# A change to a kernel

A Trainium2 kernel in raw Bass. Each change is traced through the code before it is run; then its result is given, and at the end why.

## The inputs

From the reference program:

~~~python
kernel_name = 'mk_adaln_ffn_d2_seqx_r8_6e1f3c'
~~~

The reference program's inputs, by name, type and shape:

~~~text
x: float32 [4, 256, 128]
cond_1024: float32 [4, 128]
L0_cond_Wxz: float32 [128, 128]
L0_cond_bxz: float32 [128]
L0_cond_Whz: float32 [128, 128]
L0_cond_bhz: float32 [128]
L0_cond_Wxr: float32 [128, 128]
L0_cond_bxr: float32 [128]
L0_cond_Whr: float32 [128, 128]
L0_cond_bhr: float32 [128]
L0_cond_Wxh: float32 [128, 128]
L0_cond_bxh: float32 [128]
L0_cond_Whh: float32 [128, 128]
L0_cond_bhh: float32 [128]
L0_cond_Whq: float32 [128, 128]
L0_cond_bhq: float32 [128]
L0_ffn_Wg: float32 [128, 8]
L0_ffn_W1: float32 [8, 128, 512]
L0_ffn_b1: float32 [8, 512]
L0_ffn_W2: float32 [8, 512, 128]
L0_ffn_b2: float32 [8, 128]
L1_cond_conv_b: float32 [128]
L1_cond_Wp: float32 [128, 128]
L1_cond_bp: float32 [128]
L1_cond_Ws: float32 [128, 64]
L1_cond_bs: float32 [64]
L1_cond_A_log: float32 [64]
L1_cond_dt_log: float32 [64]
L1_cond_Wo: float32 [64, 128]
L1_cond_bo: float32 [128]
L1_ffn_router_w: float32 [7, 128]
L1_ffn_routing_bias: float32 [7]
L1_ffn_sw1: float32 [352, 128]
L1_ffn_sw2: float32 [128, 352]
L1_ffn_sw3: float32 [352, 128]
L1_ffn_ew1: float32 [7, 352, 128]
L1_ffn_ew2: float32 [7, 128, 352]
L1_ffn_ew3: float32 [7, 352, 128]
~~~

## The kernel

This version passes the check below. Parts that the changes do not touch are left out, as marked.

~~~python
from contextlib import ExitStack
import concourse.bass as bass
from concourse import mybir
F32 = mybir.dt.float32
BF16 = mybir.dt.bfloat16
U32 = mybir.dt.uint32
ALU = mybir.AluOpType
ACT = mybir.ActivationFunctionType
AX_X = mybir.AxisListType.X
P = 128
B, T, D = 4, 256, 128
STEPS = 32
BLOCKS = T // STEPS
SLOTS = BLOCKS + 1
E0, H0 = 8, 512
HC = H0 // P
CAP = 269
NS = 64
KCONV = 4
E1, I1 = 8, 352
WARM_A, WARM_B = 480, 480
WARM_FIRST = 512
IC = (128, 128, 96)
TILES = B * T // P
GRP = 512
MPG = GRP // P
def adaln_ffn_kernel(nc, a, out):
    with ExitStack() as ctx:
        def sb(name, shape, dt=F32):
            return ctx.enter_context(nc.sbuf_tensor(name, shape, dt))
        def psum(name):
            return ctx.enter_context(nc.psum_tensor(name, [P, 512], F32))
        def sem(name):
            return ctx.enter_context(nc.semaphore(name))
# ... lines 35 to 37 left out
        qbias = sb("qbias", [P, 1])
        h0 = sb("h0", [P, B])
        consts = sb("consts", [P, 4, P])
        iota8 = sb("iota8", [P, 8])
        wg = sb("wg", [P, E0])
        w1 = sb("w1", [P, E0, H0])
        b1 = sb("b1", [P, E0, HC])
        w2 = sb("w2", [P, E0, HC, D])
        b2 = sb("b2", [BLOCKS * E0, BLOCKS, D])
        ident, m_before, m_same, m_below = (consts[:, k, :] for k in range(4))
# ... lines 48 to 51 left out
        G = sb("G", [P, B, STEPS])
# ... lines 53 to 61 left out
        warm = sb("warm", [P, 512], BF16)
# ... lines 63 to 69 left out
        oh = [sb("oh%d" % k, [P, SLOTS, E0]) for k in range(2)]
        cnt = sb("cnt", [P, SLOTS, E0])
        A = [sb("A%d" % k, [P, SLOTS, D]) for k in range(2)]
# ... lines 73 to 97 left out
        U = sb("U", [P, GRP])
        S = sb("S", [P, GRP])
        Yg = sb("Yg", [P, GRP])
        xc = sb("xc", [P, B * T])
        rw = sb("rw", [P, 7])
        rb = sb("rb", [1, 7])
        v1 = sb("v1", [P, E1, I1])
        v3 = sb("v3", [P, E1, I1])
        v2a = sb("v2a", [P, E1, 2, D])
        v2b = sb("v2b", [IC[2], E1, D])
        prob = sb("prob", [P, TILES, 8])
        pr_e = sb("pr_e", [P, TILES, 7])
        ptop = sb("ptop", [P, TILES, 8])
        pidx = sb("pidx", [P, TILES, 8], U32)
        pidf = sb("pidf", [P, TILES])
        pw = sb("pw", [P, TILES])
        ptw = sb("ptw", [P, TILES])
        prt = sb("prt", [P, TILES])
        psel = sb("psel", [P, TILES])
        wt = sb("wt", [P, TILES, 8])
        sg = sb("sg", [P, 2, GRP])
        hh = sb("hh", [P, 2, 3, GRP])
        acc = sb("acc", [P, TILES, D])
        bank = [psum("bank%d" % k) for k in range(8)]
        pre = [bank[g][:, 0:P].rearrange("p (b t) -> p b t", b=B) for g in range(3)]
        ps_h = [bank[3 + k][:, :].rearrange("p (c t) -> p c t", c=HC) for k in range(2)]
        ps_y = bank[5][:, 0:D]
        ps_misc = bank[6]
        ps_warm = bank[7][:, :]
        in_gru, in_moe, in_rec, in_l1 = sem("in_gru"), sem("in_moe"), sem("in_rec"), sem("in_l1")
        pool_set = sem("pool_set")
# ... lines 129 to 141 left out
        xc_ps, xc_done = sem("xc_ps"), sem("xc_done")
        rl_ps, rt, e_act = sem("rl_ps"), sem("rt"), sem("e_act")
        res_ps, res_done = sem("res_ps"), sem("res_done")
        g1_ps, g3_ps, silu_done, hh_done, out_ps, acc2 = (sem("g1_ps"), sem("g3_ps"), sem("silu_done"),
                                                         sem("hh_done"), sem("out_ps"), sem("acc2"))
        stored = sem("stored")
        def up_cnt(s, e):
            return 8 * (s - 1) + e + 2
        def gelu_cnt(s, e):
            return 8 * (s - 1) + e + 3
        def down_cnt(s, e):
            return 8 * (s - 1) + e + 4
        N_ROUTE = 6
        N_GRU_IN, N_MOE_IN, N_REC_IN, N_L1_IN = 7, 6, 8, 5
        block = ctx.enter_context(nc.Block())
        @block.sync
        def _(sp):
            for dst, src in ((x_sb[:, 0:BLOCKS * P], "xT"), (gw[:, :, :], "gw"), (gbias[:, :, :], "gbias"),
                             (qbias[:, :], "qbias"), (h0[:, :], "h0"), (consts[:, :, :], "consts"),
                             (alog[:, :], "alog")):
                sp.dma_start(dst, a[src]).then_inc(in_gru, 16)
            for dst, src in ((wg[:, :], "wg"), (w1[:, :, :], "w1"), (b1[:, :, :], "b1"), (w2[:, :, :, :], "w2"),
                             (b2[:, :, :], "b2"), (iota8[:, :], "iota8")):
                sp.dma_start(dst, a[src]).then_inc(in_moe, 16)
            for dst, src in ((wp[:, :], "wp"), (ws[:, :], "ws"), (wo[:, :], "wo"), (cb[:, :], "cb"),
                             (bpb[:, :], "bpb"), (bs[:, :], "bs"), (bo[:, :], "bo"), (rw[:, :], "rw")):
                sp.dma_start(dst, a[src]).then_inc(in_rec, 16)
            for dst, src in ((rb[:, :], "rb"), (v1[:, :, :], "v1"), (v3[:, :, :], "v3"),
                             (v2a[:, :, :, :], "v2a"), (v2b[:, :, :], "v2b")):
                sp.dma_start(dst, a[src]).then_inc(in_l1, 16)
            for g in range(2):
                sp.wait_ge(acc2, E1 * MPG * (g + 1))
                sp.dma_start(out[g * GRP:(g + 1) * GRP, :].rearrange("(m p) d -> p m d", p=P),
                             acc[:, g * MPG:(g + 1) * MPG, :]).then_inc(stored, 16)
            sp.wait_ge(stored, 32)
        @block.gpsimd
        def _(pool):
            nc.gpsimd.memset(xp[:, :, BLOCKS * P:], 0.0)
            nc.gpsimd.memset(ones_row[:, :], 1.0)
            nc.gpsimd.memset(warm[:, :], 1.0)
            nc.gpsimd.memset(x1p[:, :, 0:KCONV - 1], 0.0)
            nc.gpsimd.memset(hT[0][:, :, :], 0.0)
            nc.gpsimd.memset(hT[1][:, :, :], 0.0).then_inc(gelu_done, 1)
            nc.gpsimd.memset(oh[0][:, 0, :], 0.0)
            nc.gpsimd.memset(oh[1][:, 0, :], 0.0)
            nc.gpsimd.memset(A[0][:, 0, :], 0.0)
            nc.gpsimd.memset(A[1][:, 0, :], 0.0).then_inc(down_ps, 1)
            nc.gpsimd.memset(prob[:, :, :], -1.0)
            nc.gpsimd.memset(pref[:, 0:2, :], 0.0).then_inc(pool_set, 1)
        @block.tensor
        def _(pe):
            def mm(o, lhsT, rhs, start=False, stop=False):
                return nc.tensor.matmul(o, lhsT, rhs, start=start, stop=stop, skip_group_check=True)
            def keep_warm(n):
                mm(ps_warm[:, 0:n], warm[:, 0:P], warm[:, 0:n], start=True, stop=True)
            def x_products(i):
                if i >= 1:
                    pe.wait_ge(xp_done, i)
                for g in range(3):
                    last = mm(ps_misc[:, g * P:(g + 1) * P], gw[:, g, :], x_sb[:, i * P:(i + 1) * P],
                              start=(g == 0), stop=True)
                last.then_inc(xp_ps, 1)
            def inject(g, i):
                return mm(bank[g][:, 0:P], ident, xp[:, g, bass.ds(i * P, P)], start=True)
            def y_product(i):
                pe.wait_ge(g_rdy, i * STEPS + 1)
                mm(ps_misc[:, 0:P], wq_g, G[:, :, :].rearrange("p b t -> p (b t)"), start=True, stop=True)\
                    .then_inc(yt_ps, 1)
            def router_product(s):
                pe.wait_ge(yt_done, s)
                mm(ps_misc[:, 0:E0], yT[:, :], wg[:, :], start=True, stop=True).then_inc(lg_ps, 1)
            def up(s, e, c):
                if c == 0:
                    pe.wait_ge(gelu_done, gelu_cnt(s, e - 2))
                    if e == 0:
                        pe.wait_ge(yt_done, s)
                m = mm(ps_h[e % 2][:, c, :], w1[:, e, c * P:(c + 1) * P], yT[:, :], start=(c == 0), stop=True)
                if c == HC - 1:
                    m.then_inc(up_ps, 1)
            def down(s, e, c):
                if c == 0:
                    pe.wait_ge(gelu_done, gelu_cnt(s, e))
                    pe.wait_ge(acc_done, down_cnt(s, e - 1))
                m = mm(ps_y, hT[e % 2][:, c, :], w2[:, e, c, :], start=(c == 0), stop=(c == HC - 1))
                if c == HC - 1:
                    m.then_inc(down_ps, 1)
# ... lines 228 to 237 left out
            def first_side(i, t, half):
                keep_warm(WARM_FIRST)
                if half == 1 and t % 4 == 1 and t // 4 + 1 < BLOCKS:
                    x_products(t // 4 + 1)
# ... lines 242 to 283 left out
            def positions():
                pe.wait_ge(pref_done, BLOCKS)
                o = ps_misc[:, 0:BLOCKS * E0]
                mm(o, m_before, cnt[:, 1:, :], start=True)
                mm(o, m_same, pref[:, 1:SLOTS, :])
                mm(o, m_below, pref[:, SLOTS:SLOTS + 1, :].to_broadcast([P, BLOCKS, E0]), stop=True).then_inc(pos_ps, 1)
# ... lines 290 to 316 left out
            x1_product(BLOCKS - 1)
            pe.wait_ge(in_rec, 16 * N_REC_IN)
            pe.wait_ge(conv_step, 8)
            def project(o, w, source):
                for g in range(2):
                    last = mm(o[NS * g:NS * (g + 1), :], w, source(g), start=True, stop=True)
                return last
            project(bank[2], wp[:, NS:], lambda g: conv[:, 2 * g:2 * g + 2, :]).then_inc(cproj_ps, 1)
            project(bank[3], wp[:, 0:NS], lambda g: conv[:, 2 * g:2 * g + 2, :]).then_inc(bproj_ps, 1)
            project(bank[4], ws[:, :], lambda g: x1p[:, 2 * g:2 * g + 2, KCONV - 1:]).then_inc(u_ps, 1)
            pe.wait_ge(in_l1, 16 * N_L1_IN)
            for m in range(TILES):
                b, h = m // 2, m % 2
                last = mm(bank[6 + m // 4][:, (m % 4) * P:(m % 4 + 1) * P],
                          x1p[:, b, KCONV - 1 + h * P:KCONV - 1 + (h + 1) * P], ident, start=(m % 4 == 0), stop=True)
            last.then_inc(res_ps, 1)
            for g in range(2):
                if g == 0:
                    pe.wait_ge(rec, 6)
                rows = slice(NS * g, NS * (g + 1))
                mm(bank[g][:, :], wo[rows, :], Yg[rows, :], start=True, stop=True).then_inc(xc_ps, 1)
            pe.wait_ge(xc_done, 2)
            for m in range(TILES):
                o = bank[4][:, m * 7:(m + 1) * 7]
                mm(o, xc[:, m * P:(m + 1) * P], rw[:, :], start=(m == 0))
                last = mm(o, ones_row[:, :], rb[:, :], stop=True)
            last.then_inc(rl_ps, 1)
            def ups(g, e, c):
                k = (g * E1 + e) * 3 + c
                n = IC[c]
                cols = slice(c * P, c * P + n)
                rhs = xc[:, g * GRP:(g + 1) * GRP]
                if k >= 2:
                    pe.wait_ge(hh_done, k - 1)
                if k < 1:
                    pe.wait_ge(xc_done, 2)
                mm(bank[k % 2 * 2][0:n, :], v1[:, e, cols], rhs, start=True, stop=True).then_inc(g1_ps, 1)
                mm(bank[k % 2 * 2 + 1][0:n, :], v3[:, e, cols], rhs, start=True, stop=True).then_inc(g3_ps, 1)
            def outs(g, e):
                q = g * E1 + e
                pe.wait_ge(hh_done, 3 * q + 3)
                if q < 2:
                    pe.wait_ge(res_done, 2)
                else:
                    pe.wait_ge(acc2, MPG * (q - 1))
                for m in range(MPG):
                    o = bank[6 + q % 2][:, m * P:(m + 1) * P]
                    for c in range(3):
                        w = v2a[:, e, c, :] if c < 2 else v2b[:, e, :]
                        last = mm(o, hh[0:IC[c], q % 2, c, m * P:(m + 1) * P], w,
                                  start=(m == 0 and c == 0), stop=(c == 2))
                last.then_inc(out_ps, 1)
            for q in range(2 * E1 + 1):
                if q < 2 * E1:
                    for c in range(3):
                        ups(q // E1, q % E1, c)
                if q >= 1:
                    outs((q - 1) // E1, (q - 1) % E1)
        @block.scalar
        def _(act):
            nc.scalar.preload_act_table_set("natural_log_exp_and_others")
            act.wait_ge(in_gru, 16 * N_GRU_IN)
            nc.scalar.activation(sp_t[:, :], alog[:, :], ACT.Abs).then_inc(dec_act, 1)
            act.wait_ge(dec_act, 1)
            nc.scalar.activation(sp_t[:, :], sp_t[:, :], ACT.Exp, scale=-1.0).then_inc(dec_act, 1)
            act.wait_ge(dec_act, 2)
            nc.scalar.activation(sp_t[:, :], sp_t[:, :], ACT.Ln, bias=1.0).then_inc(dec_act, 1)
            nc.scalar.activation(sp_r[:, :], alog[:, :], ACT.Relu).then_inc(dec_act, 1)
            nc.scalar.preload_act_table_set("gelu_apprx_tanh_and_others")
            def xp_evac(g, k):
                o = nc.scalar.activation(xp[:, g, k * P:(k + 1) * P], ps_misc[:, g * P:(g + 1) * P], ACT.Identity,
                                         bias=gb[:, g:g + 1])
                if g == 2:
                    o.then_inc(xp_done, 1)
            def gelu(s, e, c):
                if c == 0:
                    act.wait_ge(up_ps, up_cnt(s, e))
                    act.wait_ge(down_ps, down_cnt(s, e - 2))
                g = nc.scalar.activation(hT[e % 2][:, c, :], ps_h[e % 2][:, c, :], ACT.Gelu_apprx_tanh,
                                         bias=b1[:, e, c:c + 1])
                if c == HC - 1:
                    g.then_inc(gelu_done, 1)
            def gap_tanh(s):
                act.wait_ge(route, N_ROUTE * (s - 1) + 2)
                nc.scalar.activation(tgap[:, :], gap[:, :], ACT.Tanh, scale=0.5).then_inc(gap_act, 1)
            act.wait_ge(gbias_sum, 1)
            act.wait_ge(xp_ps, 1)
            for g in range(3):
                xp_evac(g, 0)
            def side(i, t):
                e = t // 4 - 1
                gelu(i if e >= 0 else i - 1, e % E0, t % 4)
            def late_side(i, t):
                if t == 8:
                    gap_tanh(i)
            def first_side(i, t):
                k = t // 4 + 1
                if t % 4 == 3 and k < BLOCKS:
                    act.wait_ge(xp_ps, k + 1)
                    for g in range(3):
                        xp_evac(g, k)
            def gru_block(i, side, late_side):
                for t in range(STEPS):
# ... lines 420 to 424 left out
                    nc.scalar.activation(tz[:, :], pre[1][:, :, t], ACT.Tanh, scale=0.5).then_inc(z_act, 1)
                    act.wait_ge(h_pre, n + 1)
                    nc.scalar.activation(ht[:, :], pre[2][:, :, t], ACT.Tanh).then_inc(h_act, 1)
                    late_side(i, t)
            gru_block(0, first_side, lambda i, t: None)
            act.wait_ge(in_moe, 16 * N_MOE_IN)
            act.wait_ge(pool_set, 1)
            with act.Fori(1, BLOCKS) as i:
                gru_block(i, side, late_side)
            for c in range(HC):
                gelu(SLOTS - 2, 7, c)
            for e in range(E0):
                for c in range(HC):
                    gelu(SLOTS - 1, e, c)
                if e == 0:
                    gap_tanh(SLOTS - 1)
            act.wait_ge(in_rec, 16 * N_REC_IN)
            act.wait_ge(cproj_ps, 1)
            nc.scalar.activation(Cg[:, :], bank[2][:, :], ACT.Tanh, bias=bpb[:, 1:2]).then_inc(c_act, 1)
            nc.scalar.preload_act_table_set("natural_log_exp_and_others")
            act.wait_ge(bproj_ps, 1)
            nc.scalar.activation(Bt[:, :], bank[3][:, :], ACT.Abs, bias=bpb[:, 0:1]).then_inc(sp_act, 1)
            nc.scalar.activation(Bg[:, :], bank[3][:, :], ACT.Relu, bias=bpb[:, 0:1]).then_inc(sp_act, 1)
            act.wait_ge(sp_act, 1)
            nc.scalar.activation(Bt[:, :], Bt[:, :], ACT.Exp, scale=-1.0).then_inc(sp_act, 1)
            act.wait_ge(sp_act, 3)
            nc.scalar.activation(Bt[:, :], Bt[:, :], ACT.Ln, bias=1.0).then_inc(sp_act, 1)
            for g in range(2):
                act.wait_ge(xc_ps, g + 1)
                nc.scalar.activation(xc[:, g * GRP:(g + 1) * GRP], bank[g][:, :], ACT.Identity,
                                     bias=bo[:, 0:1]).then_inc(xc_done, 1)
            act.wait_ge(rt, 1)
            nc.scalar.activation(pr_e[:, :, :], pr_e[:, :, :], ACT.Exp, scale=-1.0).then_inc(e_act, 1)
            nc.scalar.preload_act_table_set("silu_and_others")
            for k in range(2 * E1 * 3):
                n = IC[k % 3]
                act.wait_ge(g1_ps, k + 1)
                if k >= 2:
                    act.wait_ge(hh_done, k - 1)
                nc.scalar.activation(sg[0:n, k % 2, :], bank[k % 2 * 2][0:n, :], ACT.Silu).then_inc(silu_done, 1)
        @block.vector
        def _(dve):
            V = nc.vector
            dve.wait_ge(in_gru, 16 * N_GRU_IN)
            V.tensor_tensor(gb[:, :], gbias[:, :, 0], gbias[:, :, 1], ALU.add).then_inc(gbias_sum, 1)
            for k, (src, f) in enumerate(((3, 0.25), (3, -0.5), (4, 0.5), (5, 0.25), (6, 0.5))):
                V.tensor_scalar(gws[:, k, :], gw[:, src, :], f, None, ALU.mult).then_inc(weights_scaled, 1)
            V.memset(bank[4][:, :], 0.0).then_inc(up_ps, 1)
            dve.wait_ge(pool_set, 1)
            V.tensor_scalar(Q4[:, :], h0[:, :], 4.0, None, ALU.mult).then_inc(q_rdy, 1)
            V.memset(P2[:, :], 0.0).then_inc(p_rdy, 1)
            V.memset(G[:, :, :], 0.0).then_inc(acc_done, 1)
            dve.wait_ge(acc_done, 1)
            V.tensor_scalar(G[:, :, STEPS - 1], h0[:, :], 2.0, None, ALU.mult).then_inc(g_rdy, 1)
            dve.wait_ge(dec_act, 4)
            V.tensor_tensor(sp_v[:, :], sp_t[:, :], sp_r[:, :], ALU.add).then_inc(dec_dve, 1)
            dve.wait_ge(dec_dve, 1)
            V.tensor_tensor(decay[:, :], sp_v[:, 0:1], sp_v[:, 1:2], ALU.mult).then_inc(dec_dve, 1)
            dve.wait_ge(dec_dve, 2)
            V.tensor_scalar(decay[:, :], decay[:, :], -1.0, 1.0, ALU.mult, ALU.add).then_inc(dec_dve, 1)
            dve.wait_ge(dec_dve, 3)
            V.tensor_copy(decay_row[:, :], decay[:, 0:1].to_broadcast([P, T])).then_inc(dec_dve, 1)
            def yt_evac(s):
                dve.wait_ge(yt_ps, s)
                dve.wait_ge(up_ps, up_cnt(s - 1, E0 - 1))
                V.tensor_scalar(yT[:, :], ps_misc[:, 0:P], qbias[:, 0:1], None, ALU.add).then_inc(yt_done, 1)
            def route_step(s, k):
                if k == 0:
# ... lines 493 to 500 left out
                if k == 2:
                    o = V.tensor_copy(idxf[:, :], idx8[:, 0:2])
                if k in (3, 4):
                    o = V.tensor_scalar(oh[k - 3][:, bass.ds(s, 1), :].rearrange("p a e -> p (a e)"), iota8[:, :],
                                        idxf[:, k - 3:k - 2], None, ALU.is_equal)
                if k == 5:
                    o = V.tensor_tensor(cnt[:, bass.ds(s, 1), :], oh[0][:, bass.ds(s, 1), :],
                                        oh[1][:, bass.ds(s, 1), :], ALU.add)
                o.then_inc(route, 1)
            def gates(s, k):
                dve.wait_ge(gap_act, s)
                V.tensor_scalar(gate[k][:, bass.ds(s, 1)], tgap[:, :], 0.5 - k, 0.5, ALU.mult, ALU.add)
# ... lines 513 to 553 left out
            def no_side(i, t, half):
                pass
# ... lines 556 to 593 left out
            def diagonals(k):
                if k >= 2:
                    dve.wait_ge(x1_ps, k - 1)
                for j in range(2):
                    V.tensor_scalar(diag[j][:, k % 2, :], ident, kg[j][:, k:k + 1], None, ALU.mult).then_inc(diag_done, 1)
            def x1_evac(k):
                steps = slice(KCONV - 1 + k * STEPS, KCONV - 1 + (k + 1) * STEPS)
                dve.wait_ge(x1_ps, k + 1)
                V.tensor_tensor(x1p[:, :, steps], bank[k % 2][:, 0:P].rearrange("p (b t) -> p b t", b=B),
                                x_sb[:, k * P:(k + 1) * P].rearrange("p (b t) -> p b t", b=B), ALU.add).then_inc(x1_done, 1)
# ... lines 604 to 614 left out
            for e in range(E0):
# ... lines 616 to 621 left out
                if e >= 1:
                    x1_evac(e - 1)
                    diagonals(e)
            dve.wait_ge(in_rec, 16 * N_REC_IN)
            convolve(0, 0, T - STEPS)
            x1_evac(BLOCKS - 1)
            convolve(1, T - STEPS, T)
            dve.wait_ge(sp_act, 4)
            V.tensor_tensor(Bg[:, :], Bg[:, :], Bt[:, :], ALU.add).then_inc(rec, 1)
            dve.wait_ge(rec, 1)
            dve.wait_ge(u_ps, 1)
            V.scalar_tensor_tensor(out=U[:, :], in0=bank[4][:, :], scalar=bs[:, 0:1], in1=Bg[:, :],
                                   op0=ALU.add, op1=ALU.mult).then_inc(rec, 1)
            dve.wait_ge(rec, 2)
            for b in range(2):
                V.tensor_tensor_scan(S[:, b * T:(b + 1) * T], decay_row[:, :], U[:, b * T:(b + 1) * T], 0.0,
                                     ALU.mult, ALU.add).then_inc(rec, 1)
            dve.wait_ge(c_act, 1)
            for b in range(2):
                dve.wait_ge(rec, 3 + b)
                cols = slice(b * T, (b + 1) * T)
                V.scalar_tensor_tensor(out=Yg[:, cols], in0=S[:, cols], scalar=sp_v[:, 1:2], in1=Cg[:, cols],
                                       op0=ALU.mult, op1=ALU.mult).then_inc(rec, 1)
            dve.wait_ge(res_ps, 1)
            for h in range(2):
                V.tensor_copy(acc[:, h * MPG:(h + 1) * MPG, :], bank[6 + h][:, :]).then_inc(res_done, 1)
            def chained(o):
                rt_n[0] += 1
                o.then_inc(rt, 1)
                dve.wait_ge(rt, rt_n[0])
# ... lines 652 to 661 left out
            for m in range(TILES):
                o = V.max_index(out=pidx[:, m, :], in_max=ptop[:, m, :], in_values=prob[:, m, :])
            chained(o)
            V.tensor_copy(pidf[:, :], pidx[:, :, 0])
            chained(V.tensor_scalar(pw[:, :], ptop[:, :, 0], 1e-8, 1.0 - 1e-8, ALU.max, ALU.min))
            chained(V.tensor_scalar(ptw[:, :], pw[:, :], 0.5, 1e-8, ALU.add, ALU.add))
            chained(V.tensor_scalar(ptw[:, :], ptw[:, :], 0.5, 2.0, ALU.max, ALU.min))
            chained(V.reciprocal(prt[:, :], ptw[:, :]))
            chained(V.tensor_tensor(psel[:, :], pw[:, :], prt[:, :], ALU.mult))
            for m in range(TILES):
                o = V.tensor_scalar(wt[:, m, :], iota8[:, :], pidf[:, m:m + 1], psel[:, m:m + 1], ALU.is_equal, ALU.mult)
            chained(o)
            chained(V.tensor_scalar(wt[:, :, 7], prt[:, :], 0.5, None, ALU.mult))
            def gated(k):
                n = IC[k % 3]
                q = k // 3
                dve.wait_ge(g3_ps, k + 1)
                dve.wait_ge(silu_done, k + 1)
                if q >= 2:
                    dve.wait_ge(out_ps, q - 1)
                V.tensor_tensor(hh[0:n, q % 2, k % 3, :], sg[0:n, k % 2, :], bank[k % 2 * 2 + 1][0:n, :],
                                ALU.mult).then_inc(hh_done, 1)
            def add_expert(q):
                g, e = q // E1, q % E1
                dve.wait_ge(out_ps, q + 1)
                for m in range(MPG):
                    M = g * MPG + m
                    if e > 0:
                        dve.wait_ge(acc2, (q - 1) * MPG + m + 1)
                    V.scalar_tensor_tensor(out=acc[:, M, :], in0=bank[6 + q % 2][:, m * P:(m + 1) * P],
                                           scalar=wt[:, M, e:e + 1], in1=acc[:, M, :], op0=ALU.mult,
                                           op1=ALU.add).then_inc(acc2, 1)
            dve.wait_ge(res_done, 2)
            for q in range(2 * E1):
                for c in range(3):
                    gated(3 * q + c)
                if q >= 1:
                    add_expert(q - 1)
            add_expert(2 * E1 - 1)
def kernel(**inputs):
    import numpy as np
    import concourse.bacc as bacc
    from concourse.bass_utils import run_bass_kernel_spmd
    f = {k: np.asarray(v) for k, v in inputs.items()}
    c = lambda v: np.ascontiguousarray(v)
    L0, L1, M0, M1 = "L0_cond_", "L1_cond_", "L0_ffn_", "L1_ffn_"
    col = lambda v: v.reshape(-1, 1)
    tok = np.arange(P)
    b_of, t_of = tok // STEPS, tok % STEPS
    same = b_of[:, None] == b_of[None, :]
    before = same & (t_of[:, None] < t_of[None, :])
    below = b_of[:, None] < b_of[None, :]
    v1 = np.concatenate([f[M1 + "ew1"], f[M1 + "sw1"][None]])
    v3 = np.concatenate([f[M1 + "ew3"], f[M1 + "sw3"][None]])
    v2 = np.concatenate([f[M1 + "ew2"], f[M1 + "sw2"][None]])
    b2 = np.zeros((BLOCKS, E0, BLOCKS, D), np.float32)
    for k in range(BLOCKS):
        b2[k, :, k] = f[M0 + "b2"]
    b2 = b2.reshape(BLOCKS * E0, BLOCKS, D)
    both = lambda v: c(np.concatenate([v, v]))
    arrays = {
        "xT": c(f["x"].reshape(B, BLOCKS, STEPS, D).transpose(3, 1, 0, 2)).reshape(D, BLOCKS * P),
        "gw": c(np.stack([f[L0 + n].T for n in ("Wxr", "Wxz", "Wxh", "Whr", "Whz", "Whh", "Whq")], 1)),
        "gbias": c(np.stack([np.stack([f[L0 + "b" + s + g] for s in "xh"], 1) for g in "rzh"], 1)),
        "qbias": col(f[L0 + "bhq"]),
        "h0": c(f["cond_1024"].T),
        "consts": c(np.stack([np.eye(P), before, same, below], 1).astype(np.float32)),
        "iota8": np.broadcast_to(np.arange(8, dtype=np.float32), (P, 8)).copy(),
        "wg": f[M0 + "Wg"],
        "w1": c(f[M0 + "W1"].transpose(1, 0, 2)),
        "b1": c(f[M0 + "b1"].reshape(E0, HC, P).transpose(2, 0, 1)),
        "w2": c(f[M0 + "W2"].reshape(E0, HC, P, D).transpose(2, 0, 1, 3)),
        "b2": b2,
        "wp": f[L1 + "Wp"], "ws": f[L1 + "Ws"], "wo": both(f[L1 + "Wo"]),
        "cb": col(f[L1 + "conv_b"]), "bpb": both(f[L1 + "bp"].reshape(2, NS).T), "bs": both(col(f[L1 + "bs"])), "bo": col(f[L1 + "bo"]),
        "alog": both(np.stack([f[L1 + "A_log"], f[L1 + "dt_log"]], 1)),
        "rw": c(f[M1 + "router_w"].T), "rb": f[M1 + "routing_bias"].reshape(1, 7),
        "v1": c(v1.transpose(2, 0, 1)), "v3": c(v3.transpose(2, 0, 1)),
        "v2a": c(v2[:, :, :2 * P].reshape(E1, D, 2, P).transpose(3, 0, 2, 1)),
        "v2b": c(v2[:, :, 2 * P:].transpose(2, 0, 1)),
    }
    nc = bacc.Bacc("TRN2", target_bir_lowering=False, num_devices=1)
    args = {k: nc.dram_tensor("in_" + k, v.shape, F32, kind="ExternalInput").ap() for k, v in arrays.items()}
    out = nc.dram_tensor("out", (B * T, D), F32, kind="ExternalOutput").ap()
    adaln_ffn_kernel(nc, args, out)
    r = run_bass_kernel_spmd(nc, [{"in_" + k: v for k, v in arrays.items()}], core_ids=[0])
    return np.asarray(r.results[0]["out"]).reshape(B, T, D)
~~~

## The check

Each version is built for the chip and then run in the instruction-level simulator with its race detector on. The run must end, and the outputs must be finite and agree with the reference within bounds. A version can fail by a data race, a semaphore race, a deadlock, NaN or inf, wrong values, a read of memory that it has not written, or a refusal by the build. The simulator fills memory that was never written with NaN and refuses most reads of bytes that still belong to an earlier tile.

## Change 1, to the kernel above

~~~diff
--- before.py
+++ after.py
@@ -20,8 +20,10 @@
 E1, I1 = 8, 352
 WARM_A, WARM_B = 480, 480
 WARM_FIRST = 512
-IC = (128, 128, 96)
+IC1 = -(-I1 // P)
 TILES = B * T // P
+SORTED = TILES + E1 - 2
+XQ = 4
 GRP = 512
 MPG = GRP // P
 def adaln_ffn_kernel(nc, a, out):
@@ -38,7 +40,8 @@
         qbias = sb("qbias", [P, 1])
         h0 = sb("h0", [P, B])
         consts = sb("consts", [P, 4, P])
-        iota8 = sb("iota8", [P, 8])
+        iota16 = sb("iota16", [P, 16])
+        iota8 = iota16[:, 0:8]
         wg = sb("wg", [P, E0])
         w1 = sb("w1", [P, E0, H0])
         b1 = sb("b1", [P, E0, HC])
@@ -101,23 +104,45 @@
         xc = sb("xc", [P, B * T])
         rw = sb("rw", [P, 7])
         rb = sb("rb", [1, 7])
-        v1 = sb("v1", [P, E1, I1])
-        v3 = sb("v3", [P, E1, I1])
-        v2a = sb("v2a", [P, E1, 2, D])
-        v2b = sb("v2b", [IC[2], E1, D])
+        v1 = sb("v1", [P, E1, IC1 * P])
+        v3 = sb("v3", [P, E1, IC1 * P])
+        v2 = sb("v2", [P, E1, IC1, D])
+        full = sb("full", [P, 8])
+        ones8 = sb("ones8", [P, 8])
+        earlier = sb("earlier", [P, P])
+        earlier_bf = sb("earlier_bf", [P, P], BF16)
         prob = sb("prob", [P, TILES, 8])
         pr_e = sb("pr_e", [P, TILES, 7])
         ptop = sb("ptop", [P, TILES, 8])
         pidx = sb("pidx", [P, TILES, 8], U32)
         pidf = sb("pidf", [P, TILES])
+        chosen = sb("chosen", [P, TILES, 8], BF16)
+        over = sb("over", [P, 8, 8])
+        blocks_of = sb("blocks_of", [P, 8])
+        blocks_to = sb("blocks_to", [P, 8])
+        base = sb("base", [P, 8])
+        place = sb("place", [P, TILES, 8])
+        row_f = sb("row_f", [P, TILES])
+        row = sb("row", [P, TILES], U32)
+        passed = sb("passed", [1, SORTED, 8])
+        block_expert_f = sb("block_expert_f", [1, SORTED])
+        block_expert = sb("block_expert", [1, SORTED], U32)
         pw = sb("pw", [P, TILES])
         ptw = sb("ptw", [P, TILES])
         prt = sb("prt", [P, TILES])
         psel = sb("psel", [P, TILES])
-        wt = sb("wt", [P, TILES, 8])
+        pshared = sb("pshared", [P, TILES])
         sg = sb("sg", [P, 2, GRP])
-        hh = sb("hh", [P, 2, 3, GRP])
+        hh = sb("hh", [P, 2, IC1, GRP])
+        xct = sb("xct", [P, TILES, D])
+        vb = sb("vb", [P, 2, 2, IC1 * P])
+        xs = sb("xs", [P, SORTED, D])
+        xsT = sb("xsT", [P, 2, XQ * P])
+        ys = sb("ys", [P, SORTED, D])
+        yr = sb("yr", [P, TILES, D])
         acc = sb("acc", [P, TILES, D])
+        xs_dram = nc.dram_tensor("sorted_in", (SORTED * P, D), F32, kind="Internal").ap()
+        ys_dram = nc.dram_tensor("sorted_out", (SORTED * P, D), F32, kind="Internal").ap()
         bank = [psum("bank%d" % k) for k in range(8)]
         pre = [bank[g][:, 0:P].rearrange("p (b t) -> p b t", b=B) for g in range(3)]
         ps_h = [bank[3 + k][:, :].rearrange("p (c t) -> p c t", c=HC) for k in range(2)]
@@ -144,6 +169,16 @@
         res_ps, res_done = sem("res_ps"), sem("res_done")
         g1_ps, g3_ps, silu_done, hh_done, out_ps, acc2 = (sem("g1_ps"), sem("g3_ps"), sem("silu_done"),
                                                          sem("hh_done"), sem("out_ps"), sem("acc2"))
+        zeroed, xct_ps, xct_done, chosen_done = sem("zeroed"), sem("xct_ps"), sem("xct_done"), sem("chosen_done")
+        place_ps, row_done, expert_known, weights_done = (sem("place_ps"), sem("row_done"), sem("expert_known"),
+                                                          sem("weights_done"))
+        scattered, xst_ps, xst_done = sem("scattered"), sem("xst_ps"), sem("xst_done")
+        xs_loaded = [sem("xs_loaded%d" % q) for q in range(-(-SORTED // XQ))]
+        s1_ps, s3_ps, s_silu, s_hh, s_out, ys_done = (sem("s1_ps"), sem("s3_ps"), sem("s_silu"), sem("s_hh"),
+                                                      sem("s_out"), sem("ys_done"))
+        vb_done = sem("vb_done")
+        ys_stored, total = sem("ys_stored"), sem("total")
+        yr_in = [sem("yr_in%d" % m) for m in range(TILES)]
         stored = sem("stored")
         def up_cnt(s, e):
             return 8 * (s - 1) + e + 2
@@ -152,7 +187,8 @@
         def down_cnt(s, e):
             return 8 * (s - 1) + e + 4
         N_ROUTE = 6
-        N_GRU_IN, N_MOE_IN, N_REC_IN, N_L1_IN = 7, 6, 8, 5
+        N_GRU_IN, N_MOE_IN, N_REC_IN, N_L1_IN = 7, 6, 8, 6
+        XQS = [(q, min(q + XQ, SORTED)) for q in range(0, SORTED, XQ)]
         block = ctx.enter_context(nc.Block())
         @block.sync
         def _(sp):
@@ -161,16 +197,27 @@
                              (alog[:, :], "alog")):
                 sp.dma_start(dst, a[src]).then_inc(in_gru, 16)
             for dst, src in ((wg[:, :], "wg"), (w1[:, :, :], "w1"), (b1[:, :, :], "b1"), (w2[:, :, :, :], "w2"),
-                             (b2[:, :, :], "b2"), (iota8[:, :], "iota8")):
+                             (b2[:, :, :], "b2"), (iota16[:, :], "iota16")):
                 sp.dma_start(dst, a[src]).then_inc(in_moe, 16)
             for dst, src in ((wp[:, :], "wp"), (ws[:, :], "ws"), (wo[:, :], "wo"), (cb[:, :], "cb"),
                              (bpb[:, :], "bpb"), (bs[:, :], "bs"), (bo[:, :], "bo"), (rw[:, :], "rw")):
                 sp.dma_start(dst, a[src]).then_inc(in_rec, 16)
             for dst, src in ((rb[:, :], "rb"), (v1[:, :, :], "v1"), (v3[:, :, :], "v3"),
-                             (v2a[:, :, :, :], "v2a"), (v2b[:, :, :], "v2b")):
+                             (v2[:, :, :, :], "v2"), (earlier[:, :], "earlier")):
                 sp.dma_start(dst, a[src]).then_inc(in_l1, 16)
+            sp.wait_ge(pool_set, 1)
+            sp.dma_start(xs_dram.rearrange("(j p) d -> p j d", p=P), ys[:, :, :]).then_inc(in_l1, 16)
+            for q, (lo, hi) in enumerate(XQS):
+                if q == 0:
+                    sp.wait_ge(scattered, 16 * TILES)
+                sp.dma_start(xs[:, lo:hi, :], xs_dram[lo * P:hi * P, :].rearrange("(j p) d -> p j d", p=P))\
+                    .then_inc(xs_loaded[q], 16)
+            for lo, hi in XQS:
+                sp.wait_ge(ys_done, hi)
+                sp.dma_start(ys_dram[lo * P:hi * P, :].rearrange("(j p) d -> p j d", p=P), ys[:, lo:hi, :])\
+                    .then_inc(ys_stored, 16)
             for g in range(2):
-                sp.wait_ge(acc2, E1 * MPG * (g + 1))
+                sp.wait_ge(total, MPG * (g + 1))
                 sp.dma_start(out[g * GRP:(g + 1) * GRP, :].rearrange("(m p) d -> p m d", p=P),
                              acc[:, g * MPG:(g + 1) * MPG, :]).then_inc(stored, 16)
             sp.wait_ge(stored, 32)
@@ -187,7 +234,28 @@
             nc.gpsimd.memset(A[0][:, 0, :], 0.0)
             nc.gpsimd.memset(A[1][:, 0, :], 0.0).then_inc(down_ps, 1)
             nc.gpsimd.memset(prob[:, :, :], -1.0)
+            nc.gpsimd.memset(ones8[:, :], 1.0)
+            nc.gpsimd.memset(ys[:, :, :], 0.0)
+            nc.gpsimd.memset(vb[:, :, :, I1:], 0.0)
             nc.gpsimd.memset(pref[:, 0:2, :], 0.0).then_inc(pool_set, 1)
+            pool.wait_ge(in_l1, 16 * N_L1_IN)
+            pool.wait_ge(xct_done, 2)
+            pool.wait_ge(row_done, 1)
+            for m in range(TILES):
+                nc.gpsimd.indirect_dma_start(out=xs_dram, out_offset=bass.IndirectOffsetOnAxis(row[:, m:m + 1], 0),
+                                             in_=xct[:, m, :], in_offset=None).then_inc(scattered, 16)
+            pool.wait_ge(expert_known, 1)
+            expert = [pool.value_load(block_expert[0:1, j:j + 1], min_val=0, max_val=E1 - 2) for j in range(SORTED)]
+            for j in range(SORTED):
+                if j >= 2:
+                    pool.wait_ge(s3_ps, j - 1)
+                for k, v in enumerate((v1, v3)):
+                    nc.gpsimd.tensor_copy(vb[:, j % 2, k, 0:I1].unsqueeze(1), v[:, bass.ds(expert[j], 1), 0:I1])\
+                        .then_inc(vb_done, 1)
+            pool.wait_ge(ys_stored, 16 * len(XQS))
+            for m in range(TILES):
+                nc.gpsimd.indirect_dma_start(out=yr[:, m, :], out_offset=None, in_=ys_dram,
+                                             in_offset=bass.IndirectOffsetOnAxis(row[:, m:m + 1], 0)).then_inc(yr_in[m], 16)
         @block.tensor
         def _(pe):
             def mm(o, lhsT, rhs, start=False, stop=False):
@@ -341,37 +409,91 @@
                 mm(o, xc[:, m * P:(m + 1) * P], rw[:, :], start=(m == 0))
                 last = mm(o, ones_row[:, :], rb[:, :], stop=True)
             last.then_inc(rl_ps, 1)
-            def ups(g, e, c):
-                k = (g * E1 + e) * 3 + c
-                n = IC[c]
-                cols = slice(c * P, c * P + n)
+            for m in range(TILES):
+                last = mm(bank[2 + m // 4][:, m % 4 * P:(m % 4 + 1) * P], xc[:, m * P:(m + 1) * P], ident,
+                          start=(m % 4 == 0), stop=True)
+                if m % 4 == 3:
+                    last.then_inc(xct_ps, 1)
+            def ups(g, c):
+                k = g * IC1 + c
+                cols = slice(c * P, (c + 1) * P)
                 rhs = xc[:, g * GRP:(g + 1) * GRP]
+                if k == 1:
+                    pe.wait_ge(xct_done, 2)
                 if k >= 2:
                     pe.wait_ge(hh_done, k - 1)
-                if k < 1:
-                    pe.wait_ge(xc_done, 2)
-                mm(bank[k % 2 * 2][0:n, :], v1[:, e, cols], rhs, start=True, stop=True).then_inc(g1_ps, 1)
-                mm(bank[k % 2 * 2 + 1][0:n, :], v3[:, e, cols], rhs, start=True, stop=True).then_inc(g3_ps, 1)
-            def outs(g, e):
-                q = g * E1 + e
-                pe.wait_ge(hh_done, 3 * q + 3)
-                if q < 2:
-                    pe.wait_ge(res_done, 2)
+                mm(bank[k % 2 * 2][:, :], v1[:, E1 - 1, cols], rhs, start=True, stop=True).then_inc(g1_ps, 1)
+                mm(bank[k % 2 * 2 + 1][:, :], v3[:, E1 - 1, cols], rhs, start=True, stop=True).then_inc(g3_ps, 1)
+            def outs(g):
+                pe.wait_ge(hh_done, IC1 * (g + 1))
+                for m in range(MPG):
+                    o = bank[6 + g][:, m * P:(m + 1) * P]
+                    for c in range(IC1):
+                        last = mm(o, hh[:, g, c, m * P:(m + 1) * P], v2[:, E1 - 1, c, :],
+                                  start=(m == 0 and c == 0), stop=(c == IC1 - 1))
+                last.then_inc(out_ps, 1)
+            def places():
+                o = bank[5][:, 0:(TILES + 1) * 8].rearrange("p (m e) -> p m e", e=8)
+                pe.wait_ge(chosen_done, 1)
+                mm(o[:, 0:TILES, :], earlier_bf[:, :], chosen[:, :, :], start=True)
+                for m in range(TILES):
+                    last = mm(o[:, m + 1:, :], warm[:, 0:P], chosen[:, m:m + 1, :].to_broadcast([P, TILES - m, 8]),
+                              stop=(m == TILES - 1))
+                last.then_inc(place_ps, 1)
+            pe.wait_ge(res_done, 2)
+            ups(0, 0)
+            ups(0, 1)
+            places()
+            ups(0, 2)
+            outs(0)
+            for c in range(IC1):
+                ups(1, c)
+            outs(1)
+            def turn(q):
+                lo, hi = XQS[q]
+                pe.wait_ge(xs_loaded[q], 16)
+                if q >= 2:
+                    pe.wait_ge(xst_done, q - 1)
+                for j in range(lo, hi):
+                    last = mm(bank[4 + q % 2][:, (j - lo) * P:(j - lo + 1) * P], xs[:, j, :], ident,
+                              start=(j == lo), stop=True)
+                last.then_inc(xst_ps, 1)
+            def sorted_ups(j):
+                x_block = xsT[:, j // XQ % 2, j % XQ * P:(j % XQ + 1) * P]
+                if j < 2:
+                    pe.wait_ge(hh_done, 2 * IC1)
                 else:
-                    pe.wait_ge(acc2, MPG * (q - 1))
-                for m in range(MPG):
-                    o = bank[6 + q % 2][:, m * P:(m + 1) * P]
-                    for c in range(3):
-                        w = v2a[:, e, c, :] if c < 2 else v2b[:, e, :]
-                        last = mm(o, hh[0:IC[c], q % 2, c, m * P:(m + 1) * P], w,
-                                  start=(m == 0 and c == 0), stop=(c == 2))
-                last.then_inc(out_ps, 1)
-            for q in range(2 * E1 + 1):
-                if q < 2 * E1:
-                    for c in range(3):
-                        ups(q // E1, q % E1, c)
-                if q >= 1:
-                    outs((q - 1) // E1, (q - 1) % E1)
+                    pe.wait_ge(s_hh, j - 1)
+                for k, s_ps in enumerate((s1_ps, s3_ps)):
+                    pe.wait_ge(vb_done, 2 * j + k + 1)
+                    for c in range(IC1):
+                        last = mm(bank[j % 2 * 2 + k][:, c * P:(c + 1) * P],
+                                  vb[:, j % 2, k, c * P:(c + 1) * P], x_block,
+                                  start=(c == 0), stop=True)
+                    last.then_inc(s_ps, 1)
+            def sorted_out(j):
+                if j < 2:
+                    pe.wait_ge(acc2, MPG * (j + 1))
+                else:
+                    pe.wait_ge(ys_done, j - 1)
+                pe.wait_ge(s_hh, j + 1)
+                for c in range(IC1):
+                    last = mm(bank[6 + j % 2][:, 0:P], hh[:, j % 2, c, 0:P],
+                              v2[:, bass.ds(expert[j], 1), c, :].rearrange("p a d -> p (a d)"),
+                              start=(c == 0), stop=(c == IC1 - 1))
+                last.then_inc(s_out, 1)
+            pe.wait_ge(expert_known, 1)
+            expert = [pe.value_load(block_expert[0:1, j:j + 1], min_val=0, max_val=E1 - 2) for j in range(SORTED)]
+            turn(0)
+            for j in range(SORTED + 1):
+                if j < SORTED:
+                    if j % XQ == 0:
+                        pe.wait_ge(xst_done, j // XQ + 1)
+                    sorted_ups(j)
+                if j % XQ == 1 and j // XQ + 1 < len(XQS):
+                    turn(j // XQ + 1)
+                if j >= 1:
+                    sorted_out(j - 1)
         @block.scalar
         def _(act):
             nc.scalar.preload_act_table_set("natural_log_exp_and_others")
@@ -449,6 +571,9 @@
             nc.scalar.activation(Bt[:, :], Bt[:, :], ACT.Exp, scale=-1.0).then_inc(sp_act, 1)
             act.wait_ge(sp_act, 3)
             nc.scalar.activation(Bt[:, :], Bt[:, :], ACT.Ln, bias=1.0).then_inc(sp_act, 1)
+            act.wait_ge(res_ps, 1)
+            for h in range(2):
+                nc.scalar.activation(acc[:, h * MPG:(h + 1) * MPG, :], bank[6 + h][:, :], ACT.Identity).then_inc(res_done, 1)
             for g in range(2):
                 act.wait_ge(xc_ps, g + 1)
                 nc.scalar.activation(xc[:, g * GRP:(g + 1) * GRP], bank[g][:, :], ACT.Identity,
@@ -456,12 +581,29 @@
             act.wait_ge(rt, 1)
             nc.scalar.activation(pr_e[:, :, :], pr_e[:, :, :], ACT.Exp, scale=-1.0).then_inc(e_act, 1)
             nc.scalar.preload_act_table_set("silu_and_others")
-            for k in range(2 * E1 * 3):
-                n = IC[k % 3]
+            for h in range(2):
+                act.wait_ge(xct_ps, h + 1)
+                nc.scalar.activation(xct[:, h * MPG:(h + 1) * MPG, :], bank[2 + h][:, :], ACT.Identity).then_inc(xct_done, 1)
+            for k in range(2 * IC1):
                 act.wait_ge(g1_ps, k + 1)
                 if k >= 2:
                     act.wait_ge(hh_done, k - 1)
-                nc.scalar.activation(sg[0:n, k % 2, :], bank[k % 2 * 2][0:n, :], ACT.Silu).then_inc(silu_done, 1)
+                nc.scalar.activation(sg[:, k % 2, :], bank[k % 2 * 2][:, :], ACT.Silu).then_inc(silu_done, 1)
+            for j in range(SORTED):
+                q, lo = j // XQ, j // XQ * XQ
+                if j == lo:
+                    n = (min(lo + XQ, SORTED) - lo) * P
+                    act.wait_ge(xst_ps, q + 1)
+                    if q >= 2:
+                        act.wait_ge(s1_ps, XQ * (q - 1))
+                        act.wait_ge(s3_ps, XQ * (q - 1))
+                    nc.scalar.activation(xsT[:, q % 2, 0:n], bank[4 + q % 2][:, 0:n], ACT.Identity).then_inc(xst_done, 1)
+                act.wait_ge(s1_ps, j + 1)
+                if j < 2:
+                    act.wait_ge(hh_done, 2 * IC1)
+                else:
+                    act.wait_ge(s_hh, j - 1)
+                nc.scalar.activation(sg[:, j % 2, 0:IC1 * P], bank[j % 2 * 2][:, 0:IC1 * P], ACT.Silu).then_inc(s_silu, 1)
         @block.vector
         def _(dve):
             V = nc.vector
@@ -501,7 +643,7 @@
                 if k == 2:
                     o = V.tensor_copy(idxf[:, :], idx8[:, 0:2])
                 if k in (3, 4):
-                    o = V.tensor_scalar(oh[k - 3][:, bass.ds(s, 1), :].rearrange("p a e -> p (a e)"), iota8[:, :],
+                    o = V.tensor_scalar(oh[k - 3][:, bass.ds(s, 1), :].rearrange("p a e -> p (a e)"), iota8,
                                         idxf[:, k - 3:k - 2], None, ALU.is_equal)
                 if k == 5:
                     o = V.tensor_tensor(cnt[:, bass.ds(s, 1), :], oh[0][:, bass.ds(s, 1), :],
@@ -642,9 +784,6 @@
                 cols = slice(b * T, (b + 1) * T)
                 V.scalar_tensor_tensor(out=Yg[:, cols], in0=S[:, cols], scalar=sp_v[:, 1:2], in1=Cg[:, cols],
                                        op0=ALU.mult, op1=ALU.mult).then_inc(rec, 1)
-            dve.wait_ge(res_ps, 1)
-            for h in range(2):
-                V.tensor_copy(acc[:, h * MPG:(h + 1) * MPG, :], bank[6 + h][:, :]).then_inc(res_done, 1)
             def chained(o):
                 rt_n[0] += 1
                 o.then_inc(rt, 1)
@@ -662,42 +801,75 @@
             for m in range(TILES):
                 o = V.max_index(out=pidx[:, m, :], in_max=ptop[:, m, :], in_values=prob[:, m, :])
             chained(o)
-            V.tensor_copy(pidf[:, :], pidx[:, :, 0])
+            chained(V.tensor_copy(pidf[:, :], pidx[:, :, 0]))
+            dve.wait_ge(in_l1, 16 * N_L1_IN)
+            V.tensor_copy(earlier_bf[:, :], earlier[:, :])
+            V.tensor_tensor(chosen[:, :, :], pidf[:, :].unsqueeze(2).to_broadcast([P, TILES, 8]),
+                            iota8.unsqueeze(1).to_broadcast([P, TILES, 8]), ALU.is_equal).then_inc(chosen_done, 1)
+            def gated(k):
+                g = k // IC1
+                dve.wait_ge(g3_ps, k + 1)
+                dve.wait_ge(silu_done, k + 1)
+                V.tensor_tensor(hh[:, g, k % IC1, :], sg[:, k % 2, :], bank[k % 2 * 2 + 1][:, :], ALU.mult).then_inc(hh_done, 1)
+            def add_shared(g):
+                dve.wait_ge(out_ps, g + 1)
+                for m in range(MPG):
+                    M = g * MPG + m
+                    V.scalar_tensor_tensor(out=acc[:, M, :], in0=bank[6 + g][:, m * P:(m + 1) * P],
+                                           scalar=pshared[:, M:M + 1], in1=acc[:, M, :], op0=ALU.mult,
+                                           op1=ALU.add).then_inc(acc2, 1)
+            gated(0)
+            gated(1)
+            counts = bank[5][:, 0:(TILES + 1) * 8].rearrange("p (m e) -> p m e", e=8)
+            chained(V.tensor_scalar(full[:, :], iota8, float(P), None, ALU.mult))
+            dve.wait_ge(place_ps, 1)
+            chained(V.tensor_tensor(over[:, :, :], counts[:, TILES, :].unsqueeze(2).to_broadcast([P, 8, 8]),
+                                    full[:, :].unsqueeze(1).to_broadcast([P, 8, 8]), ALU.is_gt))
+            chained(V.tensor_reduce(blocks_of[:, :], over[:, :, :], AX_X, ALU.add))
+            chained(V.tensor_tensor_scan(blocks_to[:, :], ones8[:, :], blocks_of[:, :], 0.0, ALU.mult, ALU.add))
+            chained(V.tensor_tensor(base[:, :], blocks_to[:, :], blocks_of[:, :], ALU.subtract))
+            chained(V.scalar_tensor_tensor(out=place[:, :, :], in0=base[:, :].unsqueeze(1).to_broadcast([P, TILES, 8]),
+                                           scalar=float(P), in1=counts[:, 0:TILES, :], op0=ALU.mult, op1=ALU.add))
+            chained(V.tensor_tensor(place[:, :, :], place[:, :, :], chosen[:, :, :], ALU.mult))
+            chained(V.tensor_reduce(row_f[:, :], place[:, :, :], AX_X, ALU.add))
+            V.tensor_copy(row[:, :], row_f[:, :]).then_inc(row_done, 1)
+            gated(2)
+            chained(V.tensor_tensor(passed[:, :, :], iota16[0:1, 0:SORTED].unsqueeze(2).to_broadcast([1, SORTED, 8]),
+                                    blocks_to[0:1, :].unsqueeze(1).to_broadcast([1, SORTED, 8]), ALU.is_ge))
+            chained(V.tensor_reduce(block_expert_f[:, :], passed[:, :, :], AX_X, ALU.add))
+            V.tensor_scalar(block_expert[:, :], block_expert_f[:, :], float(E1 - 2), None, ALU.min).then_inc(expert_known, 1)
             chained(V.tensor_scalar(pw[:, :], ptop[:, :, 0], 1e-8, 1.0 - 1e-8, ALU.max, ALU.min))
             chained(V.tensor_scalar(ptw[:, :], pw[:, :], 0.5, 1e-8, ALU.add, ALU.add))
             chained(V.tensor_scalar(ptw[:, :], ptw[:, :], 0.5, 2.0, ALU.max, ALU.min))
             chained(V.reciprocal(prt[:, :], ptw[:, :]))
             chained(V.tensor_tensor(psel[:, :], pw[:, :], prt[:, :], ALU.mult))
+            chained(V.tensor_scalar(pshared[:, :], prt[:, :], 0.5, None, ALU.mult))
+            gated(3)
+            gated(4)
+            dve.wait_ge(res_done, 2)
+            add_shared(0)
+            gated(5)
+            add_shared(1)
+            def sorted_evac(j):
+                dve.wait_ge(s_out, j + 1)
+                V.tensor_copy(ys[:, j, :], bank[6 + j % 2][:, 0:P]).then_inc(ys_done, 1)
+            for j in range(SORTED):
+                if j < 2:
+                    dve.wait_ge(out_ps, j + 1)
+                else:
+                    dve.wait_ge(s_out, j - 1)
+                dve.wait_ge(s3_ps, j + 1)
+                dve.wait_ge(s_silu, j + 1)
+                V.tensor_tensor(hh[:, j % 2, :, 0:P], sg[:, j % 2, 0:IC1 * P].rearrange("p (c t) -> p c t", t=P),
+                                bank[j % 2 * 2 + 1][:, 0:IC1 * P].rearrange("p (c t) -> p c t", t=P), ALU.mult).then_inc(s_hh, 1)
+                if j >= 1:
+                    sorted_evac(j - 1)
+            sorted_evac(SORTED - 1)
             for m in range(TILES):
-                o = V.tensor_scalar(wt[:, m, :], iota8[:, :], pidf[:, m:m + 1], psel[:, m:m + 1], ALU.is_equal, ALU.mult)
-            chained(o)
-            chained(V.tensor_scalar(wt[:, :, 7], prt[:, :], 0.5, None, ALU.mult))
-            def gated(k):
-                n = IC[k % 3]
-                q = k // 3
-                dve.wait_ge(g3_ps, k + 1)
-                dve.wait_ge(silu_done, k + 1)
-                if q >= 2:
-                    dve.wait_ge(out_ps, q - 1)
-                V.tensor_tensor(hh[0:n, q % 2, k % 3, :], sg[0:n, k % 2, :], bank[k % 2 * 2 + 1][0:n, :],
-                                ALU.mult).then_inc(hh_done, 1)
-            def add_expert(q):
-                g, e = q // E1, q % E1
-                dve.wait_ge(out_ps, q + 1)
-                for m in range(MPG):
-                    M = g * MPG + m
-                    if e > 0:
-                        dve.wait_ge(acc2, (q - 1) * MPG + m + 1)
-                    V.scalar_tensor_tensor(out=acc[:, M, :], in0=bank[6 + q % 2][:, m * P:(m + 1) * P],
-                                           scalar=wt[:, M, e:e + 1], in1=acc[:, M, :], op0=ALU.mult,
-                                           op1=ALU.add).then_inc(acc2, 1)
-            dve.wait_ge(res_done, 2)
-            for q in range(2 * E1):
-                for c in range(3):
-                    gated(3 * q + c)
-                if q >= 1:
-                    add_expert(q - 1)
-            add_expert(2 * E1 - 1)
+                dve.wait_ge(yr_in[m], 16)
+                dve.wait_ge(acc2, m + 1)
+                V.scalar_tensor_tensor(out=acc[:, m, :], in0=yr[:, m, :], scalar=psel[:, m:m + 1], in1=acc[:, m, :],
+                                       op0=ALU.mult, op1=ALU.add).then_inc(total, 1)
 def kernel(**inputs):
     import numpy as np
     import concourse.bacc as bacc
@@ -714,6 +886,9 @@
     v1 = np.concatenate([f[M1 + "ew1"], f[M1 + "sw1"][None]])
     v3 = np.concatenate([f[M1 + "ew3"], f[M1 + "sw3"][None]])
     v2 = np.concatenate([f[M1 + "ew2"], f[M1 + "sw2"][None]])
+    fill = IC1 * P - I1
+    v1, v3 = (np.pad(v, ((0, 0), (0, fill), (0, 0))) for v in (v1, v3))
+    v2 = np.pad(v2, ((0, 0), (0, 0), (0, fill)))
     b2 = np.zeros((BLOCKS, E0, BLOCKS, D), np.float32)
     for k in range(BLOCKS):
         b2[k, :, k] = f[M0 + "b2"]
@@ -726,7 +901,8 @@
         "qbias": col(f[L0 + "bhq"]),
         "h0": c(f["cond_1024"].T),
         "consts": c(np.stack([np.eye(P), before, same, below], 1).astype(np.float32)),
-        "iota8": np.broadcast_to(np.arange(8, dtype=np.float32), (P, 8)).copy(),
+        "iota16": np.broadcast_to(np.arange(16, dtype=np.float32), (P, 16)).copy(),
+        "earlier": (tok[:, None] < tok[None, :]).astype(np.float32),
         "wg": f[M0 + "Wg"],
         "w1": c(f[M0 + "W1"].transpose(1, 0, 2)),
         "b1": c(f[M0 + "b1"].reshape(E0, HC, P).transpose(2, 0, 1)),
@@ -737,8 +913,7 @@
         "alog": both(np.stack([f[L1 + "A_log"], f[L1 + "dt_log"]], 1)),
         "rw": c(f[M1 + "router_w"].T), "rb": f[M1 + "routing_bias"].reshape(1, 7),
         "v1": c(v1.transpose(2, 0, 1)), "v3": c(v3.transpose(2, 0, 1)),
-        "v2a": c(v2[:, :, :2 * P].reshape(E1, D, 2, P).transpose(3, 0, 2, 1)),
-        "v2b": c(v2[:, :, 2 * P:].transpose(2, 0, 1)),
+        "v2": c(v2.reshape(E1, D, IC1, P).transpose(3, 0, 2, 1)),
     }
     nc = bacc.Bacc("TRN2", target_bir_lowering=False, num_devices=1)
     args = {k: nc.dram_tensor("in_" + k, v.shape, F32, kind="ExternalInput").ap() for k, v in arrays.items()}
~~~

### Trace

1. The diff, hunk by hunk.
- Constants: `IC1` = 3, `SORTED` = 8+8-2 = 14, `XQ` = 4.
- `iota16` replaces `iota8`, which becomes a slice of it.
- Weights `v1`, `v3`, `v2` are padded to 384. New SBUF tiles, and DRAM `xs_dram`, `ys_dram` of 1792 rows.
- New semaphores; `N_L1_IN` = 6; `XQS` = (0,4),(4,8),(8,12),(12,14).
- SP: zero-fill of `xs_dram`, four loads, four stores, waits on `total`.
- Pool: three memsets, eight scatters, weight copies into `vb`, eight gathers.
- PE: transposes into banks 2, 3; shared expert in banks 0-3, 6, 7; `places` in bank 5; sorted blocks in banks 0-7.
- ACT: residual evacuation moves here; `xct`, `xsT`, Silu.
- DVE: residual copy and `wt` removed; routing positions, `sorted_evac`, final sum added.
- Host: padding, `iota16`, `earlier`, `v2`.

2. Is the input count right? The last list still holds five transfers (rb, v1, v3, v2, earlier), and the zero-fill also increments `in_l1`: 6*16 = 96. Every wait on it is for the full 96, so partial counts do not matter. The zero-fill reads `ys` after `pool_set`, whose increment rides on the Pool memset after those of `ys` and `vb`. Pool's queue is FIFO and the increment is on the last instruction's completion over all cores. That closes it.

3. Are 14 blocks enough? Seven routed experts over 1024 tokens need at most floor((1024+7*127)/128) = 14 blocks. `over` compares the count with 0,128,...,896, so the sum is the ceiling; a count of 1024 gives 8. `base = blocks_to - blocks_of` is the exclusive prefix. Rows stay below 1792.

4. Does `places` compute ranks with correct accumulation? The first matmul has start=True over slots 0..7 of bank 5 and clears the bits of the whole bank, as the Trainium skill's PSUM page says. At m = 0 the output is `o[:, 1:, :]`, eight slots against `TILES - m` = 8. Slot 8 has its bit clear and is overwritten, the others add. At m = 7 one slot is left. Slot 8 holds totals. `earlier[k,m]` is k < m, the transposed stationary form, so slot m plus ranks is correct. Operands are all bf16 ones and zeros, exact in fp32 PSUM. `earlier_bf` is copied before `chosen` on DVE, and `chosen_done` is on the later instruction. `warm` was set at the start.

5. Same-engine hazards on DVE. `pidf`, `full`, `over`, `blocks_of`, `blocks_to`, `base`, `place`, `row_f`, `passed`, `block_expert_f`, `psel`, `pshared` all pass through `chained`, which waits on `rt`. `chosen` is read back by DVE for `place`; that is covered by `dve.wait_ge(place_ps, 1)`, since PE waited on `chosen_done`. ACT waits only for `rt` 1, which all schedules reach in one way. `counts` is the only PSUM input in each instruction.

6. Block to expert: for j, `passed` counts experts with blocks_to <= j. A used block gives its own expert; an unused one gives 8, clipped to 6. `value_load` bounds 0..6 match. Pool and PE both wait `expert_known` 1. Fourteen registers per engine remain live; the Trainium skill does not state a limit.

7. Does moving the residual to ACT dead-lock? ACT waits `res_ps` after the Ln with `sp_act` 4. PE's residual matmuls need only `in_l1` and earlier work, before `rec` 6. So ACT proceeds, then takes `xc_ps`. Identity was already used under that table set. PE waits `res_done` 2 before bank 6 is rewritten; DVE waits it before `add_shared`.

8. Banks 2, 3 for `xct`: their former readers are ACT's Cg, Abs and Relu, ahead of `xc_done` on the FIFO ACT queue; PE waited `xc_done` 2. `ups` at k = 1 takes banks 2, 3 after `xct_done` 2. At k = 0 banks 0, 1 were freed by `xc_done` 2.

9. Shared expert order. DVE: `chosen_done`, gated(0), gated(1), positions, gated(2). PE: k=0, k=1, places, k=2 (hh_done 1), outs(0) (hh_done 3), k=3 (2), k=4 (3), k=5 (4), outs(1) (6). DVE gated(3), gated(4), add_shared(0) on `out_ps` 1, gated(5), add_shared(1). Each wait is met by an earlier instruction; `sg` is reused under `hh_done` k-1. No cycle.

10. Scatter. Pool waits for zero-fill, `xct_done` 2 and `row_done` 1. Each row index is unique: base plus rank within the expert. The eight scatters are not ordered among themselves; do they touch the same bytes? Only if two tokens share a row, which step 4 excludes. SP loads `xs` after `scattered` 128, the full count. Whether the detector goes by real rows is not shown by any line.

11. `vb` reuse: for j = 2 Pool waits `s3_ps` 1, after both products of block 0; PE completes in order. PE waits `vb_done` 2j+1 and 2j+2. Only columns 0..351 are copied; 352..383 hold the zeros of the memset. GpSimd reads SBUF only.

12. Sorted loop, j = 0: PE waits `hh_done` 6, so banks 0-3 are free. turn(0) uses bank 4, last read for router logits, turn(1) bank 5, last read as `counts`; both reads precede `expert_known` on DVE. j = 5: `s_hh` 4 covers block 3's gating, and that gating waited `s_silu` 4, so both banks of the pair are read. turn(2) there waits `xst_done` 1. ACT at j = 8 waits `s1_ps` and `s3_ps` 4 before rewriting `xsT[:, 0]`, whose readers were blocks 0..3. j = 13: ups, then sorted_out(12), then at j = 14 sorted_out(13). No turn(4) is asked for.

13. Output banks 6, 7: j < 2 waits `acc2` 4 or 8; later `ys_done` j-1 covers block j-2. `hh` for j < 2 waits `out_ps` j+1, later `s_out` j-1. DVE's evacuation of j-1 needs PE's sorted_out(j-1), placed after sorted_ups(j), which needs only s_hh j-1. That is satisfied, so no cycle.

14. Return. SP stores at `ys_done` 4, 8, 12, 14; Pool waits `ys_stored` 64, the total. Each gather has its own semaphore. DVE waits `yr_in[m]` 16 and `acc2` m+1, increments `total`; SP waits 4 and 8. All `ys_dram` rows are written before the gathers. Unfilled rows are finite, from the zero-filled `xs_dram`.

15. Layouts. `v1` is padded on its hidden axis, `v2` on its last, then [P,E1,3,D] matches `v2[:, e, c, :]`. `xct` is tokens by features, `xsT` features by tokens, and sorted_out gives tokens by features. Top weight `psel` and shared weight 0.5*`prt` equal the former `wt` columns.

16. Space: new tiles add roughly 40 KiB per partition. Visible large tiles, with estimates for unprinted ones, reach about 190 KB against about 208 KiB; the full total cannot be formed. Partly left-out functions do not touch the new tiles in any printed line, but for `route_step`, which reads `iota8`, now a slice of `iota16`.

17. Weighing: no fault is established. The riskiest access is the scatter into `xs_dram`, closed by the unique rows of `row` and `sp.wait_ge(scattered, 16 * TILES)`. The remaining doubt is the space total and detector treatment of indirect writes. The forecast is a pass.

Verdict before the run: it passes the check (chance of passing: 70 in 100).

### Result

The version passed the check.

## Why change 1 passed

A near version failed with a semaphore race:

~~~text
SemaphoreRace: PE (I-1805) waits for semaphore $170 xs_loaded >= 16, which can be met by SP (I-81) (incremented it to 16) and also by SP (I-84) (incremented it to 64): on hardware the wait may pass after either.
~~~

From that version to this one:

~~~diff
--- before.py
+++ after.py
@@ -173,9 +173,11 @@
         place_ps, row_done, expert_known, weights_done = (sem("place_ps"), sem("row_done"), sem("expert_known"),
                                                           sem("weights_done"))
-        scattered, xs_loaded, xst_ps, xst_done = sem("scattered"), sem("xs_loaded"), sem("xst_ps"), sem("xst_done")
+        scattered, xst_ps, xst_done = sem("scattered"), sem("xst_ps"), sem("xst_done")
+        xs_loaded = [sem("xs_loaded%d" % q) for q in range(-(-SORTED // XQ))]
         s1_ps, s3_ps, s_silu, s_hh, s_out, ys_done = (sem("s1_ps"), sem("s3_ps"), sem("s_silu"), sem("s_hh"),
                                                       sem("s_out"), sem("ys_done"))
         vb_done = sem("vb_done")
-        ys_stored, yr_in, total = sem("ys_stored"), sem("yr_in"), sem("total")
+        ys_stored, total = sem("ys_stored"), sem("total")
+        yr_in = [sem("yr_in%d" % m) for m in range(TILES)]
         stored = sem("stored")
         def up_cnt(s, e):
@@ -210,5 +212,5 @@
                     sp.wait_ge(scattered, 16 * TILES)
                 sp.dma_start(xs[:, lo:hi, :], xs_dram[lo * P:hi * P, :].rearrange("(j p) d -> p j d", p=P))\
-                    .then_inc(xs_loaded, 16)
+                    .then_inc(xs_loaded[q], 16)
             for lo, hi in XQS:
                 sp.wait_ge(ys_done, hi)
@@ -254,5 +256,5 @@
             for m in range(TILES):
                 nc.gpsimd.indirect_dma_start(out=yr[:, m, :], out_offset=None, in_=ys_dram,
-                                             in_offset=bass.IndirectOffsetOnAxis(row[:, m:m + 1], 0)).then_inc(yr_in, 16)
+                                             in_offset=bass.IndirectOffsetOnAxis(row[:, m:m + 1], 0)).then_inc(yr_in[m], 16)
         @block.tensor
         def _(pe):
@@ -450,5 +452,5 @@
             def turn(q):
                 lo, hi = XQS[q]
-                pe.wait_ge(xs_loaded, 16 * (q + 1))
+                pe.wait_ge(xs_loaded[q], 16)
                 if q >= 2:
                     pe.wait_ge(xst_done, q - 1)
@@ -865,5 +867,5 @@
             sorted_evac(SORTED - 1)
             for m in range(TILES):
-                dve.wait_ge(yr_in, 16 * (m + 1))
+                dve.wait_ge(yr_in[m], 16)
                 dve.wait_ge(acc2, m + 1)
                 V.scalar_tensor_tensor(out=acc[:, m, :], in0=yr[:, m, :], scalar=psel[:, m:m + 1], in1=acc[:, m, :],
~~~

The easiest place to break was the four `xs` loads. SP issues them back to back after one wait for `scattered`, so all four can be in flight while PE starts `turn(0)`. The line that keeps this right is `pe.wait_ge(xs_loaded[q], 16)`, paired with `.then_inc(xs_loaded[q], 16)`: each semaphore has one load, and 16 is its full count.

The near version shared one `xs_loaded` and waited `16 * (q + 1)`. Its message names the PE wait for 16, which SP I-81 (to 16) and I-84 (to 64) can both meet. The rule comes from the message, and the Trainium skill's DMA page agrees: with two DMAs in flight on one semaphore, a later one's engine completions can fill the count before the earlier has landed. PE could then transpose blocks 0 to 3 from bytes not yet loaded; on a chip, not run.

The eight gathers shared `yr_in` with waits `16 * (m + 1)`; the change gives them `yr_in[m]`. The message does not name them, so that second race is likely rather than shown. `in_l1`, `scattered` and `ys_stored` are also shared by several DMAs, but their waits ask for the whole totals: 96, 128 and 64.

The trace in hindsight. Steps 2 and 14 came nearest to the deciding rule: step 2 with "Every wait on it is for the full 96, so partial counts do not matter", and step 14 with "Each gather has its own semaphore" and the full 64 on `ys_stored`. No step tested `xs_loaded[q]`: step 10 stopped at `scattered` and step 12 at `xst_done`. Step 17 called the scatter the riskiest access, so the near version's real fault was passed over.

Step 13 is false in "needs only s_hh j-1": `sorted_ups(j)` also waits `vb_done` 2j+1 and 2j+2, and the loop waits `xst_done` before it where j is a multiple of 4. Its finding survives, because Pool's copies for j wait only for `s3_ps` j-1, from an earlier block, and `xst_done` needs only a `turn` that PE issued earlier and work of earlier blocks.

Step 16's 190 KB rested on estimates for unprinted tiles. The pass settles its space doubt and, for this simulator run, the detector's treatment of indirect writes.

To carry over. When a change puts several DMAs in flight, check each wait on their semaphore: a wait for part of the shared total needs a semaphore of its own for the DMAs that it counts, unless each increment that it does not count is ordered after the wait or after the increments that it counts, while a wait for the whole total may share one.
